# A change to a kernel

A Trainium2 kernel in Tile. Each change is traced through the code before it is run; then its result is given, and at the end why.

## The kernel

This version passes the check below. Parts that the changes do not touch are left out, as marked.

~~~python
import heapq
from contextlib import ExitStack
import concourse.bass as bass
import concourse.tile as tile
from concourse import bass_isa, mybir
from concourse._compat import with_exitstack
from concourse.masks import make_identity
F32 = mybir.dt.float32
BF16 = mybir.dt.bfloat16
U32 = mybir.dt.uint32
AF = mybir.ActivationFunctionType
ALU = mybir.AluOpType
AX = mybir.AxisListType
P = 128
C = 256
NK = C // P
TOK = 4096
NT = TOK // P
CH = 4
NCHUNK = NT // CH
CW = CH * P
G = 32
GC = C // G
ROW = 64
CODES = 1024
CK = 32
HEADS = 4
DH = 32
URGENT = 3000
LAG1, LEN1 = 0.06, 0.7
LAGR = 0.03
# ... lines 32 to 37 stand in the diff
    tc: tile.TileContext,
    x, xT, emb, emb_rows, wf, bf, wg, bg, wh, bh,
    w1, b1, w2, b2, w3, b3,
    w_qkv, w_out, b_out, gamma, beta,
    out,
):
    nc = tc.nc
    nb = x.shape[0]
    ctx.enter_context(nc.allow_non_contiguous_dma(reason="small weight vectors"))
# ... lines 47 to 53 stand in the diff
    wts = ctx.enter_context(tc.tile_pool(name="wts", bufs=1))
    small = ctx.enter_context(tc.tile_pool(name="small", bufs=2))
    dram = ctx.enter_context(tc.tile_pool(name="dram", bufs=2, space=bass.MemoryType.DRAM))
    ps_m = ctx.enter_context(tc.tile_pool(name="ps_m", bufs=4, space=bass.MemoryType.PSUM))
    ps_w = ctx.enter_context(tc.tile_pool(name="ps_w", bufs=2, space=bass.MemoryType.PSUM))
    def bank(name):
        return ps_m.tile([P, 512], F32, tag="pm", name=name)
    def wide(name):
        return ps_w.tile([P, 1024], F32, tag="pw", name=name)
    ident = const.tile([P, P], F32, name="ident")
    make_identity(nc, ident)
    def blocks(name, size, value):
        t = const.tile([P, P], F32, name=name)
# ... lines 67 to 70 left out
            out=v, in_=v, compare_op=ALU.is_ge, fill=0.0, base=0,
            pattern=[[-size, n], [0, size]], channel_multiplier=1,
        )
        nc.gpsimd.affine_select(
            out=v, in_=v, compare_op=ALU.is_ge, fill=0.0, base=size - 1,
            pattern=[[size, n], [0, size]], channel_multiplier=-1,
        )
        return t
    gmat = blocks("gmat", GC, 1.0 / GC)
    ngmat = const.tile([P, P], F32, name="ngmat")
    nc.vector.tensor_scalar(ngmat, gmat, -1.0, None, ALU.mult)
    dmat = const.tile([P, P], F32, name="dmat")
    nc.vector.tensor_tensor(dmat, ident, gmat, ALU.subtract)
    hmask = blocks("hmask", DH, 1.0)
    neg_mat = s1p.tile([P, P], F32, tag="t4", name="neg_mat", bufs=5)
    nc.vector.memset(neg_mat, -1.0)
    neg32 = const.tile([P, 32], F32, name="neg32")
    nc.vector.memset(neg32, -1.0)
    half = const.tile([P, 1], F32, name="half")
# ... lines 90 to 95 stand in the diff
    ones3 = const.tile([P, P], BF16, name="ones3")
    nc.gpsimd.memset(ones3, 0.0)
    nc.gpsimd.memset(ones3[0:PARTS, :], 1.0)
    below = const.tile([P, PARTS - 1], F32, name="below")
    nc.gpsimd.memset(below, 1.0)
    nc.gpsimd.affine_select(
# ... lines 102 to 104 left out
    def row_tile(name):
        t = const.tile([P, 2, C], BF16, name=name)
        nc.gpsimd.memset(t, 0.0)
        return t
    h_row, qv_row, x_row = row_tile("h_row"), row_tile("qv_row"), row_tile("x_row")
    def put_row(dst, v, weight, tag, plus=None):
        v3 = small.tile([P, NK, PARTS], F32, tag="v3", name=f"v3_{tag}")
        nc.scalar.copy(v3, v.unsqueeze(2).to_broadcast([P, NK, PARTS]))
        pb = bank(f"prow_{tag}")
        weight(pb[:PARTS, :C], v3, plus)
        row = small.tile([PARTS, C], F32, tag="prow", name=f"row_{tag}", bufs=1)
        nc.scalar.copy(row, pb[:PARTS, :C])
        for n in range(PARTS - 1):
            top = small.tile([PARTS, C], BF16, tag="ptop", name=f"top_{tag}_{n}", bufs=1)
            nc.gpsimd.tensor_copy(top, row)
            off = small.tile([PARTS, C], F32, tag="poff", name=f"off_{tag}_{n}", bufs=1)
            nc.gpsimd.tensor_tensor(off, top, below[0:PARTS, n : n + 1].to_broadcast([PARTS, C]), ALU.mult)
            nc.gpsimd.tensor_tensor(row, row, off, ALU.subtract)
        nc.gpsimd.tensor_copy(dst[0:PARTS, :, :], row.unsqueeze(1).to_broadcast([PARTS, 2, C]))
    def by_weight(w):
        def make(out, v3, plus):
            for k in range(NK):
                nc.tensor.matmul(
                    out, lhsT=v3[:, k, :], rhs=w[:, k, :], start=(k == 0), stop=(plus is None and k == NK - 1),
                    skip_group_check=True,
                )
            for k in range(NK if plus is not None else 0):
                nc.tensor.matmul(
                    out[:, k * P : (k + 1) * P], lhsT=plus[:, k, :], rhs=ident, start=False, stop=(k == NK - 1),
# ... lines 134 to 136 left out
    def by_identity(out, v3, plus):
        for k in range(NK):
            nc.tensor.matmul(out[:, k * P : (k + 1) * P], lhsT=v3[:, k, :], rhs=ident, start=True, stop=True)
    e_raw = s2p.tile([P, NK, CODES], F32, tag="x0b", name="e_raw", bufs=2)
# ... lines 141 to 143 left out
    e_sq = s2p.tile([P, NK, CODES], F32, tag="x2b", name="e_sq", bufs=2)
# ... lines 145 to 158 left out
    gam = s3p.tile([P, C], F32, tag="v2", name="gam", bufs=4)
# ... lines 160 to 170 left out
    bo2 = centred(b_out.rearrange("(o n) -> o n", o=1).to_broadcast([P, C]), "bo2")
    nc.vector.tensor_scalar(bo2, bo2, float(DH ** 0.5 / HEADS), None, ALU.mult)
    bfg = const.tile([P, 1], F32, name="bfg")
    for n, v in enumerate((bf, bf, bg, bg)):
        nc.scalar.dma_start(out=bfg[n * CK : (n + 1) * CK, :], in_=v.rearrange("(n o) -> n o", o=1))
    bh3 = const.tile([P, NK, PARTS], F32, name="bh3")
    for n in range(PARTS):
        nc.scalar.dma_start(out=bh3[:, :, n], in_=bh.rearrange("(k p) -> p k", p=P))
    one = const.tile([P, 1], F32, name="one")
    nc.vector.memset(one, 1.0)
    bet = const.tile([P, NK], F32, name="bet")
    nc.scalar.dma_start(out=bet, in_=beta.rearrange("(k p) -> p k", p=P))
    wrow_raw = const.tile([P, NK, 4], F32, name="wrow_raw")
    for n, w in enumerate((w1, w2, w3)):
        nc.scalar.dma_start(out=wrow_raw[:, :, n : n + 1], in_=w.rearrange("(k p o) -> p k o", p=P, o=1))
    wrow_n = const.tile([P, NK, P], F32, name="wrow_n")
    nc.vector.memset(wrow_n, 0.0)
    brow = const.tile([P, 1], F32, name="brow")
    nc.vector.memset(brow, 0.0)
    for n, bias in enumerate((b1, b2, b3)):
        for j in range(4):
            col = 32 * j + n
            nc.scalar.dma_start(out=brow[col : col + 1, :], in_=bias.rearrange("(n o) -> n o", o=1))
    attn = []
    for n in range(2):
        t = const.tile([P, CH, P], F32, name=f"attn_{n}")
        nc.vector.memset(t, 0.0)
        attn.append(t)
    m8s = []
    for n in range(4):
        t = const.tile([P, 8], F32, name=f"m8_{n}")
        nc.vector.memset(t, 3.0e38)
        m8s.append(t)
    def stats_tile(kind, name):
        return small.tile([P, NK, NCHUNK, 6], F32, tag=f"gn_st{kind}", name=name, bufs=1)
    def chunk_stats(st, xt, ch):
        for k in range(NK):
            nc.vector.bn_stats(st[:, k, ch, :], xt[:, k, :])
    def gn_finish(st, kind, b):
        tag = f"{kind}_{b}"
        mv = small.tile([P, NK, 2], F32, tag="gn_mv", name=f"mv_{tag}")
        for k in range(NK):
            nc.vector.bn_aggr(mv[:, k, :], st[:, k, :, :].rearrange("p c s -> p (c s)"))
        mean = mv[:, :, 0]
        pg = bank(f"pg_{tag}")
        nc.tensor.matmul(pg[:, 0:NK], lhsT=dmat, rhs=mean, start=True, stop=True)
        nc.tensor.matmul(pg[:, NK : 2 * NK], lhsT=ngmat, rhs=mean, start=True, stop=True)
        d2 = small.tile([P, NK], F32, tag="gn_d", name=f"d_{tag}")
        nc.scalar.activation(d2, pg[:, 0:NK], AF.Square)
        pv = bank(f"pv_{tag}")
        nc.tensor.matmul(pv[:, 0:NK], lhsT=gmat, rhs=mv[:, :, 1], start=True, stop=False)
        nc.tensor.matmul(pv[:, 0:NK], lhsT=gmat, rhs=d2, start=False, stop=True)
        scale = small.tile([P, NK], F32, tag=f"gn_s{kind}", name=f"s_{tag}", bufs=3)
        nc.scalar.activation(scale, pv[:, 0:NK], AF.Identity, bias=eps5)
        nmean = small.tile([P, NK], F32, tag=f"gn_nm{kind}", name=f"nm_{tag}", bufs=3)
        nc.scalar.copy(nmean, pg[:, NK : 2 * NK])
        nc.gpsimd.tensor_tensor(scale, scale, mhalf[:, 0:NK], ALU.pow)
        nbias = small.tile([P, NK], F32, tag=f"gn_nb{kind}", name=f"nb_{tag}", bufs=3)
        nc.gpsimd.tensor_tensor(nbias, nmean, scale, ALU.mult)
        return scale, nmean, nbias
    def scaled(t, scale, engine):
        for k in range(NK):
            v = t[:, k]
            if engine is nc.scalar:
                nc.scalar.activation(v, v, AF.Copy, scale=scale[:, k : k + 1])
            else:
                engine.tensor_scalar(v, v, scale[:, k : k + 1], None, ALU.mult)
    norm0 = {}
    def stats0(b):
# ... lines 240 to 242 left out
        for ch in range(NCHUNK):
            xt = xb.tile([P, NK, CW], F32, tag="xb", name=f"xs_{tag}_{ch}")
            nc.sync.dma_start(out=xt, in_=src[:, :, ch * CW : (ch + 1) * CW])
            chunk_stats(st, xt, ch)
            yield 1.5
        with tc.high_priority(offset=URGENT):
            norm0[b] = gn_finish(st, "n0", b)
        yield 2
    x1_d, norm1 = {}, {}
    def stage1(b):
        tag = f"s1_{b}"
        scale, _, nbias = norm0.pop(b)
        src = xT[b].rearrange("(k p) n -> p k n", p=P)
        tok = x[b].rearrange("(t p) c -> p t c", p=P)
        xt, xc, xn, nx2, pxt = {}, {}, {}, {}, {}
        def load(ch):
            xt[ch] = xa.tile([P, NK, CW], F32, tag="xa", name=f"xt_{tag}_{ch}")
            nc.sync.dma_start(out=xt[ch], in_=src[:, :, ch * CW : (ch + 1) * CW])
        def tokens(ch):
            xc[ch] = s1p.tile([P, CH, C], F32, tag="xc", name=f"xc_{tag}_{ch}")
            nc.sync.dma_start(out=xc[ch], in_=tok[:, ch * CH : (ch + 1) * CH, :])
        def norm(ch):
            xn[ch] = s1p.tile([P, NK, CW], F32, tag="xn", name=f"xn_{tag}_{ch}")
            sq = s1p.tile([P, NK, CW], F32, tag="t4", name=f"sq_{tag}_{ch}", bufs=5)
            for k in range(NK):
                nc.scalar.activation(
                    xn[ch][:, k, :], xt[ch][:, k, :], AF.Identity, bias=nbias[:, k : k + 1], scale=scale[:, k : k + 1]
                )
                nc.scalar.activation(
                    sq[:, k, :], xt[ch][:, k, :], AF.Square, bias=nbias[:, k : k + 1], scale=scale[:, k : k + 1]
                )
            px = bank(f"px_{tag}_{ch}")
            for t in range(CH):
                for k in range(NK):
                    nc.tensor.matmul(
                        px[32 * t : 32 * t + 32, :P], lhsT=neg32, rhs=sq[:, k, t * P : (t + 1) * P],
                        start=(k == 0), stop=(k == NK - 1),
                    )
            xrow = small.tile([P, P], F32, tag="xrow", name=f"xrow_{tag}_{ch}", bufs=1)
            nc.scalar.copy(xrow, px[:, :P])
            pxt[ch] = bank(f"pxt_{tag}_{ch}")
            nc.tensor.transpose(pxt[ch][:, :P], xrow, ident)
        def norm_rows(ch):
            px = pxt.pop(ch)
            nx2[ch] = small.tile([P, CH], F32, tag="x2", name=f"nx2_{tag}_{ch}")
            nc.vector.tensor_copy(nx2[ch], px[:, :P].rearrange("p (t n) -> p t n", n=32)[:, :, 0])
        st1 = stats_tile(1, f"st1_{tag}")
        x1_d[b] = []
        def back(ch):
            for k in range(NK):
                pt = bank(f"pt_{tag}_{ch}_{k}")
                for t in range(CH):
                    nc.tensor.transpose(
                        pt[:, t * P : (t + 1) * P], xc[ch][:, t, k * P : (k + 1) * P], ident
                    )
# ... lines 298 to 304 stand in the diff
        norm(0)
        norm_rows(0)
        tokens(0)
        yield 4
        for ch in range(NCHUNK):
            for t in range(CH):
                T = ch * CH + t
                nn = s1p.tile([P, CODES], F32, tag="t4", name=f"nn_{tag}_{T}", bufs=5)
                nc.scalar.activation(nn, ne2, AF.Identity, bias=nx2[ch][:, t : t + 1])
                pd = wide(f"pd_{tag}_{T}")
                for hf in range(2):
                    cols = slice(hf * 512, (hf + 1) * 512)
                    for k in range(NK):
                        nc.tensor.matmul(
                            pd[:, cols], lhsT=xn[ch][:, k, t * P : (t + 1) * P], rhs=e2[:, k, cols],
                            start=(k == 0), stop=(k == NK - 1),
                        )
                nd = s1p.tile([P, CODES], F32, tag="t4", name=f"nd_{tag}_{T}", bufs=5)
                m8 = m8s[T % 4]
                nc.vector.tensor_tensor_reduce(
                    out=nd, in0=pd, in1=nn, scale=1.0, scalar=-3.0e38, op0=ALU.add, op1=ALU.max,
                    accum_out=m8[:, 0:1],
                )
                i8 = small.tile([P, 8], U32, tag="i8", name=f"i8_{tag}_{T}", bufs=4)
                nc.vector.max_index(i8, m8, nd)
                nc.gpsimd.indirect_dma_start(
                    out=xc[ch][:, t, :], out_offset=None,
                    in_=emb_rows, in_offset=bass.IndirectOffsetOnAxis(ap=i8[:, 0:1], axis=0),
                    compute_op=ALU.add,
                )
                yield 4
                if t == 1:
                    if ch + 1 < NCHUNK:
                        norm(ch + 1)
                        yield 2
                if t == 2:
                    if ch + 1 < NCHUNK:
                        norm_rows(ch + 1)
# ... lines 343 to 348 stand in the diff
                        load(ch + 2)
        back(NCHUNK - 1)
        with tc.high_priority(offset=URGENT):
            norm1[b] = gn_finish(st1, "n1", b)
        yield 3
    x2_d, norm2 = {}, {}
    def layer1(b):
        tag = f"l1_{b}"
        scale, nmean, _ = norm1.pop(b)
        x1 = x1_d.pop(b)
        wfg_n = wts.tile([P, NK, 2 * CK], F32, tag="wfg_n", name=f"wfg_{tag}")
        load_wfg(wfg_n)
        wh_n = wts.tile([P, NK, C], F32, tag="wh_n", name=f"wh_{tag}")
        nc.sync.dma_start(out=wh_n, in_=wh.rearrange("(k p) n -> p k n", p=P))
        xt = {}
        def load(ch):
            xt[ch] = xm.tile([P, NK, CW], F32, tag="xm", name=f"xt_{tag}_{ch}")
            nc.sync.dma_start(out=xt[ch], in_=x1[ch])
        load(0)
        load(1)
        with tc.high_priority(offset=URGENT):
            scaled(wfg_n, scale, nc.scalar)
            scaled(wh_n, scale, nc.vector)
            pb = bank(f"pb_{tag}")
            for n in range(4):
                for k in range(NK):
                    nc.tensor.matmul(
                        pb[n * CK : (n + 1) * CK, 0:1], lhsT=wfg_n[:, k, (n // 2) * CK : (n // 2 + 1) * CK],
                        rhs=nmean[:, k : k + 1], start=(k == 0), stop=(k == NK - 1),
                    )
            bfg_n = small.tile([P, 1], F32, tag="bfg_n", name=f"bfg_{tag}")
            nc.scalar.activation(bfg_n, pb[:, 0:1], AF.Identity, bias=bfg)
            put_row(h_row, nmean, by_weight(wh_n), f"h_{tag}", plus=bh3)
        yield 5
        hs = {}
        st2 = stats_tile(2, f"st2_{tag}")
        def attend(ch):
            X = xt[ch]
            pfg = bank(f"pfg_{tag}_{ch}")
            HW = CW // 2
            for k in range(NK):
                for n in range(4):
                    nc.tensor.matmul(
                        pfg[n * CK : (n + 1) * CK, :HW], lhsT=wfg_n[:, k, (n // 2) * CK : (n // 2 + 1) * CK],
                        rhs=X[:, k, (n % 2) * HW : (n % 2 + 1) * HW], start=(k == 0), stop=(k == NK - 1),
                    )
            fg = s1p.tile([2 * CK, 2, HW], F32, tag="t4", name=f"fg_{tag}_{ch}", bufs=5)
            for n in range(2):
                part = slice(2 * n * CK, 2 * (n + 1) * CK)
                nc.scalar.activation(fg[:, n, :], pfg[part, :HW], AF.Identity, bias=bfg_n[part, :])
            ph = wide(f"ph_{tag}_{ch}").rearrange("p (t c) -> p t c", c=C)
            for t in range(CH):
                for k in range(NK):
                    nc.tensor.matmul(
                        ph[:, t, :], lhsT=X[:, k, t * P : (t + 1) * P], rhs=wh_n[:, k, :],
                        start=(t % 2 == 0 and k == 0), stop=False, skip_group_check=True,
                    )
                if t % 2 == 1:
                    nc.tensor.matmul(
                        ph[:, t - 1 : t + 1, :], lhsT=ones3, rhs=h_row, start=False, stop=True, skip_group_check=True
# ... lines 409 to 414 stand in the diff
                part = slice(n * CK, (n + 1) * CK)
                for t in range(2):
                    cols = slice(t * P, (t + 1) * P)
                    nc.tensor.matmul(psc[:, t, :], lhsT=fg[part, 1, cols], rhs=fg[part, 0, cols], start=True, stop=True)
                for r in range(2):
                    rows = slice(r * ROW, (r + 1) * ROW)
                    nc.scalar.activation(at[rows, 2 * n : 2 * n + 2, rows], psc[rows, 0:2, rows], AF.Tanh, scale=0.5)
            for r in range(2):
                rows = slice(r * ROW, (r + 1) * ROW)
                nc.scalar.activation(at[rows, :, rows], at[rows, :, rows], AF.Identity, scale=0.5, bias=half[rows, :])
        x2_d[b] = []
        def mix(ch):
            at = attn[ch % 2]
            po = wide(f"po_{tag}_{ch}").rearrange("p (k n) -> p k n", k=NK)
            for t in range(CH):
                for k in range(NK):
                    nc.tensor.matmul(
                        po[:, k, t * P : (t + 1) * P], lhsT=hs[ch][:, t, k * P : (k + 1) * P], rhs=at[:, t, :],
                        start=True, stop=True,
# ... lines 434 to 452 stand in the diff
    gates_d, rows_d = {}, {}
    def rows2(b):
        tag = f"r2_{b}"
        scale, nmean, _ = norm2[b]
        with tc.high_priority(offset=URGENT):
            pb = bank(f"pbr_{tag}")
            for k in range(NK):
                nc.scalar.activation(
                    wrow_n[:, k, :].rearrange("p (j n) -> p j n", n=32)[:, :, 0:3],
                    wrow_raw[:, k : k + 1, 0:3].to_broadcast([P, 4, 3]), AF.Copy, scale=scale[:, k : k + 1],
                )
            for k in range(NK):
                nc.tensor.matmul(
                    pb[:, 0:1], lhsT=wrow_n[:, k, :], rhs=nmean[:, k : k + 1], start=(k == 0), stop=(k == NK - 1)
                )
            brow_n = small.tile([P, 1], F32, tag="brow_n", name=f"brow_{tag}")
            nc.scalar.activation(brow_n, pb[:, 0:1], AF.Identity, bias=brow)
        x01 = small.tile([P, NT, 2], F32, tag="x01", name=f"x01_{tag}", bufs=3)
        rd = dram.tile([3, 2, 4, CW], F32, tag="rows", name=f"rows_{tag}", bufs=3)
        for h in range(2):
            pr = bank(f"pr_{tag}_{h}")
            for j in range(4):
                xt = xb.tile([P, NK, CW], F32, tag="xb", name=f"xr_{tag}_{h}_{j}")
                nc.sync.dma_start(out=xt, in_=x2_d[b][4 * h + j])
                part = slice(32 * j, 32 * j + 32)
                for k in range(NK):
                    nc.tensor.matmul(
                        pr[part, :], lhsT=wrow_n[:, k, part], rhs=xt[:, k, :], start=(k == 0), stop=(k == NK - 1)
                    )
# ... lines 482 to 489 stand in the diff
            nc.vector.tensor_copy(
                x01[:, 16 * h : 16 * h + 16, :].rearrange("p (j t) n -> p j t n", t=CH),
# ... lines 492 to 502 stand in the diff
        ab = small.tile([P, 2], F32, tag="ab", name=f"ab_{tag}", bufs=1)
        nc.gpsimd.partition_all_reduce(ab, ext, P, bass_isa.ReduceOp.max)
        nmax = small.tile([P, NT], F32, tag="nmax", name=f"nmax_{tag}", bufs=1)
        nc.vector.tensor_scalar(nmax, x01[:, :, 1], ab[:, 0:1], -1.0, ALU.mult, ALU.mult)
# ... lines 507 to 550 stand in the diff
        scale, nmean, _ = norm2.pop(b)
        gd, x2 = gates_d.pop(b), x2_d.pop(b)
        st3 = stats_tile(3, f"st3_{tag}")
        xm_ = small.tile([P, NK], F32, tag="xm", name=f"xm_{tag}")
# ... lines 555 to 561 stand in the diff
                out=gb,
                in_=gd[ch * CH : (ch + 1) * CH, :].rearrange("t p -> (t p)").rearrange("(o n) -> o n", o=1)
                .to_broadcast([P, CW]),
            )
            for k in range(NK):
                u = s3p.tile([P, CW], F32, tag="u2", name=f"u_{tag}_{ch}_{k}")
                nc.scalar.activation(u, gb, AF.Identity, bias=one, scale=scale[:, k : k + 1])
                nc.vector.scalar_tensor_tensor(
# ... lines 570 to 579 stand in the diff
        yield 2
    def stage3(b):
        tag = f"s3_{b}"
        dst = out[b].rearrange("(t p) c -> p t c", p=P)
        x3 = x3_d.pop(b)
        scale, nmean, xm_ = norm3.pop(b)
        wk_n = wts.tile([P, NK, P], F32, tag="wk_n", name=f"wk_{tag}")
        nc.sync.dma_start(out=wk_n, in_=w_src[:, :, 1, :])
# ... lines 588 to 594 stand in the diff
            put_row(qv_row, nmean, by_weight(wqv_n), f"qv_{tag}")
        yield 4
        nkm = small.tile([P, NCHUNK], F32, tag="nkm", name=f"nkm_{tag}")
        ks = small.tile([P, NCHUNK], F32, tag="ks", name=f"ks_{tag}")
        al = small.tile([P, NCHUNK], F32, tag="al", name=f"al_{tag}")
        ksum = small.tile([P, 1], F32, tag="ksum", name=f"ksum_{tag}")
        ctxa = wts.tile([P, P], F32, tag="ctxa", name=f"ctx_{tag}")
        qvs, qTs = {}, []
        def queries(ch):
            qv = qvs.pop(ch)
            pq = bank(f"pq_{tag}_{ch}")
            for t in range(CH):
                nc.tensor.transpose(pq[:, t * P : (t + 1) * P], qv[:, t, 0, :], ident)
# ... lines 608 to 614 stand in the diff
            nc.sync.dma_start(out=xt, in_=x3[ch])
            pk = bank(f"pk_{tag}_{ch}")
            for k in range(NK):
                nc.tensor.matmul(pk, lhsT=wk_n[:, k, :], rhs=xt[:, k, :], start=(k == 0), stop=(k == NK - 1))
            now = nkm[:, ch : ch + 1]
# ... lines 620 to 626 stand in the diff
            if ch > 0:
                nc.gpsimd.tensor_tensor(ksum, ksum, al[:, ch : ch + 1], ALU.mult)
                nc.gpsimd.tensor_tensor(ksum, ksum, ks[:, ch : ch + 1], ALU.add)
            else:
                nc.gpsimd.tensor_copy(ksum, ks[:, 0:1])
            qv = s3p.tile([P, CH, 2, P], F32, tag="u4", name=f"qv_{tag}_{ch}")
            qvs[ch] = qv
            for pr in range(CH // 2):
                pqv = bank(f"pqv_{tag}_{ch}_{pr}").rearrange("p (j n) -> p j n", j=2)
                for j in range(2):
                    t = 2 * pr + j
                    for k in range(NK):
                        nc.tensor.matmul(
                            pqv[:, j, :], lhsT=xt[:, k, t * P : (t + 1) * P], rhs=wqv_n[:, k, :],
                            start=(j == 0 and k == 0), stop=False, skip_group_check=True,
# ... lines 642 to 653 stand in the diff
            qm = small.tile([P, CH, HEADS], F32, tag="qm", name=f"qm_{tag}_{ch}")
            nc.vector.tensor_reduce(qm, q4, AX.X, ALU.max)
            nc.gpsimd.tensor_tensor(q4, q4, qm.unsqueeze(3).to_broadcast([P, CH, HEADS, DH]), ALU.subtract)
            nc.scalar.activation(qv[:, :, 0, :], qv[:, :, 0, :], AF.Exp)
            qd = small.tile([P, CH, HEADS], F32, tag="qd", name=f"qd_{tag}_{ch}")
            nc.vector.tensor_reduce(qd, q4, AX.X, ALU.add)
            nc.vector.reciprocal(qd, qd)
            nc.gpsimd.tensor_tensor(q4, q4, qd.unsqueeze(3).to_broadcast([P, CH, HEADS, DH]), ALU.mult)
            pc = bank(f"pc_{tag}_{ch}")
            for t in range(CH):
                nc.tensor.matmul(pc[:, :P], lhsT=ek[:, t, :], rhs=qv[:, t, 1, :], start=(t == 0), stop=(t == CH - 1))
            if ch > 0:
                nc.vector.scalar_tensor_tensor(
                    ctxa, ctxa, al[:, ch : ch + 1], pc[:, :P], op0=ALU.mult, op1=ALU.add
# ... lines 668 to 670 left out
            yield 5
        queries(NCHUNK - 1)
        rk = small.tile([P, 1], F32, tag="rk", name=f"rk_{tag}")
        nc.vector.reciprocal(rk, ksum)
        with tc.high_priority(offset=URGENT):
            pt = bank(f"pct_{tag}")
            nc.tensor.transpose(pt[:, :P], ctxa, ident)
            ctx_bd = wts.tile([P, P], F32, tag="ctx_bd", name=f"ctxbd_{tag}")
            nc.vector.tensor_tensor(ctx_bd, pt[:, :P], hmask, ALU.mult)
            pw = bank(f"pw_{tag}")
            nc.tensor.matmul(pw, lhsT=ctx_bd, rhs=wo2, start=True, stop=True)
            wctx = wts.tile([P, 2, C], F32, tag="wctx", name=f"wctx_{tag}")
# ... lines 683 to 725 stand in the diff
        free[stage] = start + length
        tasks.append((start, length, gen, total))
        return start + length
    for b in range(nb):
        left = nb - 1 - b
# ... lines 731 to 741 stand in the diff
    heapq.heapify(queue)
    while queue:
        now, n = heapq.heappop(queue)
        _, length, gen, total = tasks[n]
        step = next(gen, None)
        if step is not None:
            heapq.heappush(queue, (now + length * step / total, n))
# ... lines 749 to 752 left out
):
    import numpy as np
    import concourse.bacc as bacc
    from concourse.bass_utils import run_bass_kernel_spmd
    x = np.asarray(x)
    emb = np.asarray(L0_conv_embeddings)
    given = [
        ("x", x.reshape(x.shape[0], TOK, C)),
        ("xT", x.reshape(x.shape[0], TOK, C).transpose(0, 2, 1)),
        ("emb", emb),
        ("emb_rows", emb.T),
# ... lines 764 to 772 left out
    for name, a in given:
        a = np.ascontiguousarray(a)
        arrays[f"in_{name}"] = a
        args.append(nc.dram_tensor(f"in_{name}", a.shape, mybir.dt.from_np(a.dtype), kind="ExternalInput").ap())
    o = nc.dram_tensor("out_0", (x.shape[0], TOK, C), F32, kind="ExternalOutput").ap()
# ... lines 778 to 781 left out
~~~

## The check

Each version is built for the chip and then run in the instruction-level simulator with its race detector on. The run must end, and the outputs must be finite and agree with the reference within bounds. A version can fail by a data race, a semaphore race, a deadlock, NaN or inf, wrong values, a read of memory that it has not written, or a refusal by the build. The simulator fills memory that was never written with NaN and refuses most reads of bytes that still belong to an earlier tile. Tile gives a tile its slot at its first write; tiles of one tag take their slots in the order in which the code first writes them, while other ready work may be reordered; a deadlock over slots is found when the kernel is built.

## Change 1, to the kernel above

~~~diff
--- before.py
+++ after.py
@@ -32,6 +32,7 @@
 LAG2 = 0.17
 LAG3, LENG = 0.06, 0.8
 LAG4 = 0.04
+LEN3 = {0: 0.4, 1: 0.33, 2: 0.37}
 @with_exitstack
 def kernel_body(
     ctx: ExitStack,
@@ -47,7 +48,8 @@
     const = ctx.enter_context(tc.tile_pool(name="const", bufs=1))
     xa = ctx.enter_context(tc.tile_pool(name="xa", bufs=3))
     xm = ctx.enter_context(tc.tile_pool(name="xm", bufs=3))
-    xb = ctx.enter_context(tc.tile_pool(name="xb", bufs=5))
+    xb = ctx.enter_context(tc.tile_pool(name="xb", bufs=3))
+    xg = ctx.enter_context(tc.tile_pool(name="xg", bufs=2))
     s1p = ctx.enter_context(tc.tile_pool(name="s1p", bufs=2))
     s2p = ctx.enter_context(tc.tile_pool(name="s2p", bufs=1))
     s3p = ctx.enter_context(tc.tile_pool(name="s3p", bufs=2))
@@ -90,6 +92,8 @@
     nc.vector.memset(half, 0.5)
     mhalf = const.tile([P, 4], F32, name="mhalf")
     nc.vector.memset(mhalf, -0.5)
+    eps3 = const.tile([P, 1], F32, name="eps3")
+    nc.vector.memset(eps3, 1e-3)
     eps5 = const.tile([P, 1], F32, name="eps5")
     nc.vector.memset(eps5, 1e-5)
     PARTS = 3
@@ -298,7 +302,7 @@
                 nc.scalar.copy(xt[ch][:, k, :], pt)
             chunk_stats(st1, xt[ch], ch)
             d = dram.tile([P, NK, CW], F32, tag=f"x1_{ch}", name=f"x1_{tag}_{ch}")
-            nc.sync.dma_start(out=d, in_=xt.pop(ch))
+            nc.scalar.dma_start(out=d, in_=xt.pop(ch))
             x1_d[b].append(d)
         load(0)
         load(1)
@@ -343,6 +347,7 @@
                     if ch > 0:
                         back(ch - 1)
                         yield 2
+                if t == 3:
                     if ch + 1 < NCHUNK:
                         tokens(ch + 1)
                     if ch + 2 < NCHUNK:
@@ -409,6 +414,7 @@
                     )
             hs[ch] = s1p.tile([P, CH, C], F32, tag="h", name=f"h_{tag}_{ch}")
             nc.scalar.copy(hs[ch], ph)
+            yield 5
             at = attn[ch % 2]
             for n in range(2):
                 psc = bank(f"psc_{tag}_{ch}_{n}").rearrange("p (t i) -> p t i", i=P)
@@ -434,19 +440,23 @@
                     )
             nc.vector.tensor_tensor(xt[ch], po, xt[ch], ALU.add)
             chunk_stats(st2, xt[ch], ch)
-            d = dram.tile([P, NK, CW], F32, tag=f"x2_{ch}", name=f"x2_{tag}_{ch}", bufs=4)
-            nc.sync.dma_start(out=d, in_=xt[ch])
-            x2_d[b].append(d)
             if ch + 2 < NCHUNK:
                 load(ch + 2)
-        attend(0)
-        yield 6
+        def store(ch):
+            d = dram.tile([P, NK, CW], F32, tag=f"x2_{ch}", name=f"x2_{tag}_{ch}", bufs=4)
+            nc.sync.dma_start(out=d, in_=xt.pop(ch))
+            x2_d[b].append(d)
+        yield from attend(0)
+        yield 2
         for ch in range(NCHUNK):
+            if ch > 0:
+                store(ch - 1)
             if ch + 1 < NCHUNK:
-                attend(ch + 1)
-                yield 6
+                yield from attend(ch + 1)
+                yield 2
             mix(ch)
-            yield 4
+            yield 3
+        store(NCHUNK - 1)
         with tc.high_priority(offset=URGENT):
             norm2[b] = gn_finish(st2, "n2", b)
         yield 2
@@ -482,8 +492,7 @@
             rows = s1p.tile([P, CW], F32, tag="t4", name=f"rows_{tag}_{h}", bufs=5)
             nc.scalar.activation(rows, pr, AF.Identity, bias=brow_n)
             for n in range(3):
-                for j in range(4):
-                    nc.sync.dma_start(out=rd[n : n + 1, h, j, :], in_=rows[32 * j + n : 32 * j + n + 1, :])
+                nc.scalar.dma_start(out=rd[n, h], in_=rows[n : n + 97 : 32, :])
             pt = bank(f"prt_{tag}_{h}")
             for t in range(CH):
                 nc.tensor.transpose(pt[:, t * P : (t + 1) * P], rows[:, t * P : (t + 1) * P], ident)
@@ -492,11 +501,18 @@
                 pt.rearrange("p (t j n) -> p j t n", j=4, n=32)[:, :, :, 0:2],
             )
             yield 4
-        rows_d[b] = x01, rd
-    def stage2(b):
+        rows_d[b] = x01, rd, [spread_rows(rd, b, 0)]
+    def spread_rows(rd, b, h):
+        x0b = s2p.tile([P, TOK // 2], F32, tag="x0b", name=f"x0b_{b}_{h}", bufs=2)
+        x2b = s2p.tile([P, TOK // 2], F32, tag="x2b", name=f"x2b_{b}_{h}", bufs=2)
+        for dst, n in ((x0b, 0), (x2b, 2)):
+            nc.sync.dma_start(
+                out=dst, in_=rd[n : n + 1, h, :, :].rearrange("o j n -> o (j n)").to_broadcast([P, TOK // 2])
+            )
+        return x0b, x2b
+    def stage2(b, parts=1):
         tag = f"s2_{b}"
-        HT = TOK // 2
-        x01, rd = rows_d.pop(b)
+        x01, rd, halves = rows_d.pop(b)
         ext = small.tile([P, 2], F32, tag="ext", name=f"ext_{tag}", bufs=1)
         nc.vector.tensor_reduce(ext[:, 0:1], x01[:, :, 0], AX.X, ALU.max)
         nc.vector.tensor_reduce(ext[:, 1:2], x01[:, :, 0], AX.X, ALU.min, negate=True)
@@ -507,44 +523,45 @@
         nc.vector.scalar_tensor_tensor(nmax, x01[:, :, 1], ab[:, 1:2], nmax, op0=ALU.mult, op1=ALU.min)
         den = small.tile([P, 2, NT], F32, tag="den", name=f"den_{tag}", bufs=1)
         num = small.tile([P, 2, NT], F32, tag="num", name=f"num_{tag}", bufs=1)
-        halves = []
-        for h in range(2):
-            x0b = s2p.tile([P, HT], F32, tag="x0b", name=f"x0b_{tag}_{h}", bufs=2)
-            x2b = s2p.tile([P, HT], F32, tag="x2b", name=f"x2b_{tag}_{h}", bufs=2)
-            for dst, n in ((x0b, 0), (x2b, 2)):
-                nc.sync.dma_start(
-                    out=dst, in_=rd[n : n + 1, h, :, :].rearrange("o j n -> o (j n)").to_broadcast([P, HT])
-                )
-            halves.append((x0b, x2b))
+        halves.append(spread_rows(rd, b, 1))
+        gd = dram.tile([NT, P], F32, tag="gate", name=f"gd_{tag}")
+        gates_d[b] = gd
         yield 2
-        for h, (x0b, x2b) in enumerate(halves):
-            for T in range(NT):
-                ex = s2p.tile([P, HT], F32, tag="ex", name=f"ex_{tag}_{h}_{T}", bufs=2)
-                nc.scalar.activation(
-                    ex, x0b, AF.Exp, bias=nmax[:, T : T + 1], scale=x01[:, T, 1:2], accum_out=den[:, h, T : T + 1]
-                )
-                nc.vector.tensor_tensor_reduce(
-                    out=ex, in0=ex, in1=x2b, scale=1.0, scalar=0.0, op0=ALU.mult, op1=ALU.add,
-                    accum_out=num[:, h, T : T + 1],
-                )
-                yield 2.4
-        gate = small.tile([P, NT], F32, tag="gate", name=f"gate_{tag}", bufs=1)
-        nc.vector.tensor_tensor(gate, den[:, 0, :], den[:, 1, :], ALU.add)
-        nc.vector.reciprocal(gate, gate)
-        nsum = small.tile([P, NT], F32, tag="nsum", name=f"nsum_{tag}", bufs=1)
-        nc.vector.tensor_tensor(nsum, num[:, 0, :], num[:, 1, :], ALU.add)
-        nc.vector.tensor_tensor(gate, gate, nsum, ALU.mult)
-        nc.scalar.activation(gate, gate, AF.Exp, scale=-1.0)
-        nc.vector.tensor_scalar(gate, gate, 1.0, None, ALU.add)
-        nc.vector.reciprocal(gate, gate)
-        pg = bank(f"pgt_{tag}")
-        nc.tensor.transpose(pg[:NT, :P], gate, ident)
-        grow = small.tile([NT, P], F32, tag="grow", name=f"grow_{tag}")
-        nc.vector.tensor_copy(grow, pg[:NT, :P])
-        gd = dram.tile([NT, P], F32, tag="gate", name=f"gd_{tag}")
-        nc.sync.dma_start(out=gd, in_=grow)
-        gates_d[b] = gd
-        yield 4
+        rest = gate2(b) if parts > 1 else None
+        for part in range(parts):
+            those = range(part * NT // parts, (part + 1) * NT // parts)
+            for h, (x0b, x2b) in enumerate(halves):
+                for T in those:
+                    ex = s2p.tile([P, TOK // 2], F32, tag="ex", name=f"ex_{tag}_{h}_{T}", bufs=2)
+                    nc.scalar.activation(
+                        ex, x0b, AF.Exp, bias=nmax[:, T : T + 1], scale=x01[:, T, 1:2], accum_out=den[:, h, T : T + 1]
+                    )
+                    nc.vector.tensor_tensor_reduce(
+                        out=ex, in0=ex, in1=x2b, scale=1.0, scalar=0.0, op0=ALU.mult, op1=ALU.add,
+                        accum_out=num[:, h, T : T + 1],
+                    )
+                    yield 2.4
+            n = len(those)
+            cols = slice(those[0], those[0] + n)
+            gate = small.tile([P, NT], F32, tag="gate", name=f"gate_{tag}_{part}", bufs=1)[:, 0:n]
+            nc.vector.tensor_tensor(gate, den[:, 0, cols], den[:, 1, cols], ALU.add)
+            nc.vector.reciprocal(gate, gate)
+            nsum = small.tile([P, NT], F32, tag="nsum", name=f"nsum_{tag}_{part}", bufs=1)[:, 0:n]
+            nc.vector.tensor_tensor(nsum, num[:, 0, cols], num[:, 1, cols], ALU.add)
+            nc.vector.tensor_tensor(gate, gate, nsum, ALU.mult)
+            nc.scalar.activation(gate, gate, AF.Exp, scale=-1.0)
+            nc.vector.tensor_scalar(gate, gate, 1.0, None, ALU.add)
+            nc.vector.reciprocal(gate, gate)
+            pg = bank(f"pgt_{tag}_{part}")
+            nc.tensor.transpose(pg[:n, :P], gate, ident)
+            grow = small.tile([NT, P], F32, tag="grow", name=f"grow_{tag}_{part}")
+            nc.scalar.copy(grow[:n, :], pg[:n, :P])
+            nc.scalar.dma_start(out=gd[cols, :], in_=grow[:n, :])
+            yield 2
+            if rest is not None:
+                yield next(rest)
+        if rest is not None:
+            yield from rest
     x3_d, norm3 = {}, {}
     def gate2(b):
         tag = f"g2_{b}"
@@ -555,7 +572,7 @@
         nc.gpsimd.tensor_tensor(xm_, bet, nmean, ALU.subtract)
         x3 = []
         for ch in range(NCHUNK):
-            xt = xb.tile([P, NK, CW], F32, tag="xb", name=f"xg_{tag}_{ch}")
+            xt = xg.tile([P, NK, CW], F32, tag="xg", name=f"xg_{tag}_{ch}")
             nc.sync.dma_start(out=xt, in_=x2[ch])
             gb = s3p.tile([P, CW], F32, tag="gb", name=f"gb_{tag}_{ch}", bufs=1)
             nc.sync.dma_start(
@@ -570,10 +587,10 @@
                     xt[:, k, :], xt[:, k, :], nmean[:, k : k + 1], u, op0=ALU.add, op1=ALU.mult
                 )
             chunk_stats(st3, xt, ch)
+            yield 4
             d = dram.tile([P, NK, CW], F32, tag=f"x3_{ch}", name=f"x3_{tag}_{ch}", bufs=3)
             nc.sync.dma_start(out=d, in_=xt)
             x3.append(d)
-            yield 4
         with tc.high_priority(offset=URGENT):
             scale, nmean, _ = gn_finish(st3, "n3", b)
         x3_d[b], norm3[b] = x3, (scale, nmean, xm_)
@@ -588,7 +605,6 @@
         wqv_n = wts.tile([P, NK, 2 * P], F32, tag="wqv_n", name=f"wqv_{tag}")
         nc.sync.dma_start(out=wqv_n[:, :, 0:P], in_=w_src[:, :, 0, :])
         nc.sync.dma_start(out=wqv_n[:, :, P:], in_=w_src[:, :, 2, :])
-        put_row(x_row, xm_, by_identity, f"x_{tag}")
         with tc.high_priority(offset=URGENT):
             scaled(wk_n, scale, nc.scalar)
             scaled(wqv_n, scale, nc.vector)
@@ -608,7 +624,7 @@
             qT = s3p.tile([P, CW], F32, tag="v2", name=f"qT_{tag}_{ch}", bufs=4)
             nc.scalar.activation(qT, pq, AF.Copy, scale=float(DH ** -0.5))
             qd_ = dram.tile([P, CW], F32, tag=f"qT_{ch}", name=f"qd_{tag}_{ch}")
-            nc.sync.dma_start(out=qd_, in_=qT)
+            nc.scalar.dma_start(out=qd_, in_=qT)
             qTs.append(qd_)
         for ch in range(NCHUNK):
             xt = xb.tile([P, NK, CW], F32, tag="xb", name=f"xk_{tag}_{ch}")
@@ -620,7 +636,7 @@
             nc.vector.tensor_reduce(now, pk, AX.X, ALU.max, negate=True)
             if ch > 0:
                 last = nkm[:, ch - 1 : ch]
-                nc.gpsimd.tensor_scalar(now, now, last, None, ALU.min)
+                nc.vector.tensor_scalar(now, now, last, None, ALU.min)
                 nc.scalar.activation(al[:, ch : ch + 1], last, AF.Exp, scale=-1.0, bias=now)
             kx = s3p.tile([P, CW], F32, tag="v2", name=f"kx_{tag}_{ch}", bufs=4)
             nc.scalar.activation(kx, pk, AF.Exp, bias=now, accum_out=ks[:, ch : ch + 1])
@@ -642,12 +658,14 @@
                         )
                 nc.tensor.matmul(pqv, lhsT=ones3, rhs=qv_row, start=False, stop=True, skip_group_check=True)
                 nc.scalar.copy(qv[:, 2 * pr : 2 * pr + 2, :, :].rearrange("p j s n -> p j (s n)"), pqv)
+            if ch == 0:
+                put_row(x_row, xm_, by_identity, f"x_{tag}")
+            yield 5
             pkt = bank(f"pkt_{tag}_{ch}")
             for t in range(CH):
                 nc.tensor.transpose(pkt[:, t * P : (t + 1) * P], kx[:, t * P : (t + 1) * P], ident)
             ek = s3p.tile([P, CH, P], F32, tag="v2", name=f"ek_{tag}_{ch}", bufs=4)
             nc.scalar.copy(ek.rearrange("p t d -> p (t d)"), pkt)
-            yield 5
             if ch > 0:
                 queries(ch - 1)
             q4 = qv[:, :, 0, :].rearrange("p t (h d) -> p t h d", d=DH)
@@ -683,43 +701,67 @@
             nc.vector.scalar_tensor_tensor(
                 wctx, pw.rearrange("p (s c) -> p s c", s=2), rk, bo2, op0=ALU.mult, op1=ALU.add
             )
+            pw = bank(f"pwt_{tag}")
+            for k in range(NK):
+                nc.tensor.transpose(pw[:, k * P : (k + 1) * P], wctx[:, 0, k * P : (k + 1) * P], ident)
+            wT = wts.tile([P, NK, P], F32, tag="wT", name=f"wT_{tag}")
+            nc.scalar.copy(wT.rearrange("p k d -> p (k d)"), pw[:, : NK * P])
+            pw = bank(f"pgr_{tag}")
+            for k in range(NK):
+                nc.tensor.matmul(pw[:, :P], lhsT=wT[:, k, :], rhs=wT[:, k, :], start=(k == 0), stop=(k == NK - 1))
+            gram = wts.tile([P, P], F32, tag="gram", name=f"gram_{tag}")
+            nc.scalar.activation(gram, pw[:, :P], AF.Copy, scale=1.0 / C)
         yield 4
+        qs, prods, rss = {}, {}, {}
+        def form(ch):
+            qs[ch] = s3p.tile([P, CW], F32, tag="qo", name=f"qo_{tag}_{ch}")
+            nc.sync.dma_start(out=qs[ch], in_=qTs[ch])
+            pz = bank(f"pz_{tag}_{ch}")
+            nc.tensor.matmul(pz, lhsT=gram, rhs=qs[ch], start=True, stop=True)
+            prods[ch] = s3p.tile([P, CW], F32, tag="v2", name=f"qz_{tag}_{ch}", bufs=4)
+            nc.vector.tensor_tensor(prods[ch], pz, qs[ch], ALU.mult)
+        def variance(ch):
+            prod = prods.pop(ch)
+            pv = bank(f"pvr_{tag}_{ch}")
+            for t in range(CH):
+                nc.tensor.matmul(pv[:, t : t + 1], lhsT=prod[:, t * P : (t + 1) * P], rhs=one, start=True, stop=True)
+            rss[ch] = small.tile([P, CH], F32, tag="ln_rs", name=f"lrs_{tag}_{ch}")
+            nc.scalar.activation(rss[ch], pv[:, 0:CH], AF.Identity, bias=eps3)
+            nc.gpsimd.tensor_tensor(rss[ch], rss[ch], mhalf, ALU.pow)
+        form(0)
+        yield 3
+        variance(0)
+        yield 3
+        before = None
         for ch in range(NCHUNK):
             xt = xb.tile([P, NK, CW], F32, tag="xb", name=f"xo_{tag}_{ch}")
             nc.sync.dma_start(out=xt, in_=x3[ch])
-            qT = s3p.tile([P, CW], F32, tag="qo", name=f"qo_{tag}_{ch}")
-            nc.sync.dma_start(out=qT, in_=qTs[ch])
+            qT, rs = qs.pop(ch), rss.pop(ch)
             y = s3p.tile([P, CH, C], F32, tag="u4", name=f"y_{tag}_{ch}")
             for pr in range(2):
-                ss = small.tile([P, 2], F32, tag="ln_ss", name=f"lss_{tag}_{ch}_{pr}")
-                pos = []
-                for j in range(2):
-                    t = 2 * pr + j
-                    po = bank(f"po_{tag}_{ch}_{t}").rearrange("p (s c) -> p s c", s=2)
-                    nc.tensor.matmul(po, lhsT=qT[:, t * P : (t + 1) * P], rhs=wctx, start=True, stop=True)
-                    nc.scalar.activation(po[:, 0, :], po[:, 0, :], AF.Square, accum_out=ss[:, j : j + 1])
-                    pos.append(po)
-                rs = small.tile([P, 2], F32, tag="ln_rs", name=f"lrs_{tag}_{ch}_{pr}")
-                nc.gpsimd.tensor_scalar(rs, ss, 1.0 / C, 1e-3, ALU.mult, ALU.add)
-                nc.gpsimd.tensor_tensor(rs, rs, mhalf[:, 0:2], ALU.pow)
+                po = bank(f"po_{tag}_{ch}_{pr}").rearrange("p (j c) -> p j c", c=C)
                 px = bank(f"pxo_{tag}_{ch}_{pr}").rearrange("p (j c) -> p j c", c=C)
                 for j in range(2):
                     t = 2 * pr + j
+                    nc.tensor.matmul(
+                        po[:, j, :], lhsT=qT[:, t * P : (t + 1) * P], rhs=wctx[:, 1, :], start=True, stop=True
+                    )
+                    nc.scalar.activation(y[:, t, :], po[:, j, :], AF.Copy, scale=rs[:, t : t + 1])
                     for k in range(NK):
                         nc.tensor.matmul(
                             px[:, j, k * P : (k + 1) * P], lhsT=xt[:, k, t * P : (t + 1) * P], rhs=ident,
                             is_transpose=True, start=(j == 0 and k == 0), stop=False, skip_group_check=True,
                         )
                 nc.tensor.matmul(px, lhsT=ones3, rhs=x_row, start=False, stop=True, skip_group_check=True)
-                xs = s3p.tile([P, 2, C], F32, tag="v2", name=f"xs_{tag}_{ch}_{pr}", bufs=4)
-                nc.scalar.copy(xs, px)
-                for j in range(2):
-                    t = 2 * pr + j
-                    nc.vector.scalar_tensor_tensor(
-                        y[:, t, :], pos[j][:, 1, :], rs[:, j : j + 1], xs[:, j, :], op0=ALU.mult, op1=ALU.add
-                    )
+                two = y[:, 2 * pr : 2 * pr + 2, :]
+                nc.vector.tensor_tensor(two, px, two, ALU.add)
+                if pr == 0 and before is not None:
+                    nc.sync.dma_start(out=dst[:, (ch - 1) * CH : ch * CH, :], in_=before)
+                if ch + 1 < NCHUNK:
+                    (form, variance)[pr](ch + 1)
                 yield 3
-            nc.sync.dma_start(out=dst[:, ch * CH : (ch + 1) * CH, :], in_=y)
+            before = y
+        nc.sync.dma_start(out=dst[:, TOK // P - CH :, :], in_=before)
     tasks, free = [], {}
     def task(stage, ready, length, gen, total):
         start = max(ready, free.get(stage, 0.0))
@@ -731,11 +773,14 @@
         if b > 0:
             tasks.append((b - 0.7, 0.5, stats0(b), 14))
         task("search", b, 1.0, stage1(b), 160)
-        end = task("layer1", b + 1 + LAG1, LEN1 if left and b else 0.35, layer1(b), 90)
+        end = task("layer1", b + 1 + LAG1, LEN1 if left and b else 0.35, layer1(b), 88)
         task("rows", end + LAGR, 0.1, rows2(b), 8)
-        end = task("exps", end + LAG2, 1.0 if left else 0.6, stage2(b), 160)
-        end = task("gate", end + LAG3, 0.15 if left < 2 else LENG, gate2(b), 36)
-        task("layer3", end + LAG4, (0.5, 0.7)[left] if left < 2 else 1.0, stage3(b), 140)
+        if left:
+            end = task("exps", end + LAG2, 1.0, stage2(b), 160)
+            end = task("gate", end + LAG3, 0.15 if left == 1 else LENG, gate2(b), 36)
+        else:
+            end = task("exps", end + LAG2, 0.65, stage2(b, NCHUNK), 200)
+        task("layer3", end + LAG4, LEN3.get(left, 1.0), stage3(b), 160)
     for _ in stats0(0):
         pass
     queue = [(start, n) for n, (start, _, _, _) in enumerate(tasks)]
~~~

### Trace

1. Hunks in order.
- `LEN3`, task lengths: pacing of the generators, so program order.
- `xb` 5→3 slots, new `xg` with 2; `eps3` const.
- `back`: x1 store moves to the ACT queue; `tokens`/`load` move from `t == 2` to `t == 3` (tags `xc`, `xa`).
- `layer1`: `attend` becomes a generator; x2 store deferred into `store` (tag `xm`, 3 slots).
- `rows2`: one DMA from `rows[n : n + 97 : 32, :]`; `spread_rows` half 0 moves into `rows2` (`x0b`, `x2b`, 2 slots).
- `stage2(parts)`: gate per part, `gd[cols, :]`, `gate2` interleaved.
- `gate2`: tag `xg`, yield before the x3 store.
- `stage3`: `put_row(x_row)` moved; queue/engine moves; `kx` held over a yield; new `wT`, `gram`, `form`, `variance`; new output loop (`pm`, `qo`, `v2`, `ln_rs`, `u4`).

2. SBUF: `xb` drops 2×4 KiB, `xg` adds 2×4 KiB. `wT` adds 1 KiB, `gram` 512 B. The growth is about 1.5 KiB and the total cannot be formed from the printed lines.

3. `stage1`. At chunk ch, `back(ch-1)` runs at t=2 and stores and pops `xt[ch-1]`; `load(ch+2)` follows at t=3. At ch=1, live tiles are xt1, xt2, with xt0 released, so xt3 fits in 3 slots. `tokens(ch+1)` reuses the slot of `xc[ch-1]`, whose last reader `back` is earlier. At ch=7 neither runs, and `back(7)` follows the loop.

4. `layer1`, `xm` with 3 slots. Does deferring the store block a load? `mix(0)` loads xt2 with xt0, xt1 live: 3 slots. ch=1: `store(0)`, `attend(2)`, `mix(1)` loads xt3 into xt0's slot, already stored. ch=5 loads xt7 after `store(4)`. `store(7)` closes. `h` has 2 slots: `hs[ch+1]` and `hs[ch]`. The yield follows `nc.scalar.copy(hs[ch], ph)`, so no wide PSUM tile is held across it.

5. Strided DMA. `rows[n : n + 97 : 32]` for n=0 gives partitions 0,32,64,96; for n=2, 2,34,66,98. Four rows match `rd[n, h]` of shape [4, CW], and j keeps its meaning. The Trainium skill (DMA: Bandwidth & Descriptors) says the partition comes from dim 0 and warns of later dims stepping partitions; here the step is on dim 0. The one-row-step rule of the SBUF page is for compute engines. Whether the builder accepts a step of 32 partitions is not shown and stays an open risk.

6. Timeline for the data dependencies. For middle b: layer1 spans b+1.06 to b+1.76, and its yields sum to 5+7+7×10+3+2=87 of 88. `rows2` starts at b+1.79 and `stage2` at b+1.93 or later. `rows_d[b]` is set on the third `next`, at start+0.1 = b+1.89, before b+1.93. For short layer1 (0.35) the same offsets 0.03, 0.13, 0.17 hold, unless `free["rows"]` delays it, which needs a rows task ending later than this layer1's end; layer1 tasks are serial and at least 0.35 long, so it does not.

7. `x0b` slots. Can the early `spread_rows(rd, b, 0)` deadlock? It needs the slot of half 0 of b-1. For a middle batch, `stage2(b-1)` runs from about b+0.93 to b+1.93, with half 0 read in the first 32 steps, ending near b+1.42. The spread at b+1.89 comes later. For the last batch L, layer1 ends at L+1.41, the spread is issued at L+1.54, and half 0 of L-1 is last read near L+0.93+(2+76.8)/160 = L+1.42, still earlier. For b=0 and 1: `stage2(0)` starts at 1.58, and the spread of b=1 is at 2.89. Half 1 is allocated at the start of `stage2(b)`, which `free["exps"]` puts after the previous 157.6/160 run. Both halves live together for parts=8 fill the 2 slots exactly.

8. `stage2(b, 8)`. part 0: `those`=0..3, both halves write `den[:, h, 0:4]`, the gate goes to `gd[0:4]`, then `next(rest)` runs `gate2`'s head. It pops `gates_d[b]`, set before the yield, and chunk 0 reads `gd[0:4]`, just written. part 7 writes `gd[28:32]` and chunk 7 reads it. `gate2` yields once per chunk, so the 8 `next` calls all succeed, then `yield from rest` stores x3 chunk 7 and finishes. Yields: 2+8×(19.2+2+4)=203.6, so the last step falls at 0.65×203.6/200=0.662 after the start, where `norm3[b]` is set. `stage3` starts at 0.65+0.04=0.69 or later. `norm2.pop(b)` comes after `rows2` has read it.

9. `xg`, 2 slots. Chunk ch+1 is loaded after the store of ch in program order, so one `gate2` holds one tile across a yield. For the last batch, `gate2(L-1)` (0.06 to 0.21 after exps start) overlaps `gate2(L)` (first step near 0.075): two tiles, two slots. Each store precedes that generator's next load. `gb` (1 slot) is written and read inside one step. `st3` has `bufs=1` under tag `gn_st3`, and this is the next suspicion.

10. `gn_st3`. Let S be the end of exps(L-1), about L+1.93; exps(L) is ready at L+1.58 and starts at S. `gate2(L-1)` starts at S+0.06, with steps every 0.15×4/36=0.0167; chunk 7 is at S+0.177 and `gn_finish` at S+0.193. `gate2(L)` chunk 0 comes after 2+19.2+2=23.2 units, at S+0.075. Its `bn_stats(st[:, k, 0, :], …)` is the first write of `st3_g2_L`, after `st3_g2_{L-1}` was first written at S+0.06, and it must wait for the release after `bn_aggr` of L-1.

11. Does that wait close a cycle? `xg` tiles are first written in the order A0 (L-1), B0 (L), A1 at S+0.077, A2. B0 holds one slot until its stats and store. A1..A7 rotate through the other slot, each released by its own store. B1 is written at 23.2+4+21.2=48.4 units, S+0.157, between A5 (S+0.143) and A6 (S+0.160). B1 takes the free slot. Its release needs `chunk_stats` into `st3_g2_L`, which waits for `bn_aggr` of L-1. That needs A6 and A7, and A6 needs an `xg` slot, both now held by B0 and B1. In-order first writes forbid A6 from passing B1. B0 is also read by its `bn_stats`, so it cannot release. The cycle is closed.

12. Is S as assumed? With nb=2: exps(0) ends at 2.58; layer1(1) ends at 2.41, so exps(1) is ready at 2.58=S. With larger nb, `free` gives S. The overlap holds for any nb≥2. The batch size is not printed; `LEN3` keys 0, 1, 2 point to several batches.

13. Remaining places. PSUM `px`, `po` and `pz`/`pv` number at most 3 of 4 banks. `qo` and `ln_rs` hold ch and ch+1 in 2 slots. `u4` holds `y` and `before`. The DVE ops read one PSUM input each. `gram`=W·Wᵀ/C gives qᵀGq, the mean square of `q·wctx[:,0]`, matching the old variance. `x_row` is rewritten at chunk 0, and layer3 tasks are serial.

14. Weighing. The `gn_st3`/`xg` cycle of step 11 follows from program order alone for nb≥2 and is found at build. The strided DMA refusal is only possible. The forecast is a deadlock over slots.

Verdict before the run: it deadlocks (chance of passing: 12 in 100).

### Result

The version was refused by the build.

~~~text
ValueError: Not enough space for pool "small" with 9.5625 kb per partition, max_allocated=0 in MemoryType.SB. There was 8.5 kb per partition left
  Pool allocated at kernel.py:57
  line 824, in kernel: kernel_body(tc, *args, o)
~~~

## Trying a fix

Pool `small` needs 9.5625 KiB per partition and 8.5 are left, so 1.0625 KiB are missing. Change 1 added to `wts`, allocated before it, `wT` (2 × 128 × 4 B = 1 KiB) and `gram` (512 B). Step 2 counted that growth but had no total. Both need no slot of their own: `wk_n` is last read in chunk 7, before `wT` of the same shape, and `ctx_bd` before `gram`. Each next user of either tag is in a later, serial `stage3`. Sharing these tags returns 1.5 KiB without shrinking a rotating buffer. That leaves 0.4375 KiB. Of it, 384 B pay for a second `gn_st3` slot, which opens the cycle of steps 10 and 11: B0 and B1 hold both `xg` slots, waiting for statistics whose slot A6 and A7 must release.

~~~diff
--- before.py
+++ after.py
@@ -207,5 +207,5 @@
         m8s.append(t)
     def stats_tile(kind, name):
-        return small.tile([P, NK, NCHUNK, 6], F32, tag=f"gn_st{kind}", name=name, bufs=1)
+        return small.tile([P, NK, NCHUNK, 6], F32, tag=f"gn_st{kind}", name=name, bufs=2 if kind == 3 else 1)
     def chunk_stats(st, xt, ch):
         for k in range(NK):
@@ -705,10 +705,10 @@
             for k in range(NK):
                 nc.tensor.transpose(pw[:, k * P : (k + 1) * P], wctx[:, 0, k * P : (k + 1) * P], ident)
-            wT = wts.tile([P, NK, P], F32, tag="wT", name=f"wT_{tag}")
+            wT = wts.tile([P, NK, P], F32, tag="wk_n", name=f"wT_{tag}")
             nc.scalar.copy(wT.rearrange("p k d -> p (k d)"), pw[:, : NK * P])
             pw = bank(f"pgr_{tag}")
             for k in range(NK):
                 nc.tensor.matmul(pw[:, :P], lhsT=wT[:, k, :], rhs=wT[:, k, :], start=(k == 0), stop=(k == NK - 1))
-            gram = wts.tile([P, P], F32, tag="gram", name=f"gram_{tag}")
+            gram = wts.tile([P, P], F32, tag="ctx_bd", name=f"gram_{tag}")
             nc.scalar.activation(gram, pw[:, :P], AF.Copy, scale=1.0 / C)
         yield 4
~~~

After the patch 10.0 KiB are left for a `small` of 9.9375 KiB, so the pools fit with 64 B over. The shared tags follow program order inside `stage3`, and `gate2` of the last two batches no longer waits for one statistics slot, so `xg` keeps rotating. The margin is thin if the message rounds. The stepped-partition DMA in `rows2` and values in the new variance path remain untested. These risks are moderate; a pass is more likely than not. Chance of passing: 80 in 100.

The patched version passed the check.

The run confirms that the pools now fit and that the shared tags give right values; the patched version was not run on a chip. The patch cures the fault. It gives up some overlap: the next `wk_n` load and `ctx_bd` write wait for the last uses of `wT` and `gram`. No run tried the shared tags without the second `gn_st3` slot, so the need for that slot is unproven. `wctx`, as large as `wqv_n`, could share that tag too.

## Why change 1 failed

The deciding rule comes from the message: all SBUF pools open at the same time must together fit in one partition, and the pool that the build names is only the one at which the sum overflows. Before the change only spare room of roughly 0.4 KiB protected these lines. The move of `xb` slots to `xg` cancels, and `eps3` and the dropped `ln_ss` shift only tens of bytes.

On a chip. The build refuses this version, so no program exists and nothing reaches a chip.

The trace in hindsight. Step 2 counted the growth correctly, then stopped: "the total cannot be formed from the printed lines". It went on as if about 1.5 KiB were free, without adding up.

The printed tiles give, in KiB: `xa`, `xm`, `xb`, `xg` 44; `s1p` 44; `s2p` 48; `s3p` 26; `wts` 10; the larger `const` tiles about 10.9. The uses of `e2`, `ne2`, `wo2` and `bo2` imply about 16 more. That is about 199 before `small`, against the roughly 208 KiB usable stated in the Trainium skill (SBUF — State Buffer). It leaves about 9 KiB for all of `small`, whose tags, read from the printed lines with each tile rounded up to 32 B and a `gn_st` tile assumed for `stats0`, already come to about 9.5 KiB. Setup tiles borrowing the tags `t4`, `x0b` and `v2` also pointed to a full SBUF.

Step 14 ranked only the slot cycle and the strided DMA, leaving space out. The arithmetic of steps 10 and 11 recounts correctly, but no run tested that cycle: the first build stopped earlier, over space, and the patched version already has the second `gn_st3` slot. The strided DMA of step 5 stands unchanged in the patched version, which built and passed, so that open risk is settled for the check.

To carry over. When a change adds SBUF tiles to a kernel whose pools already near 208 KiB per partition, add up bytes times slots for every tag, inferring unprinted shapes from their uses, even if the growth is only a KiB or two. Rank that sum beside any fault found in the schedule.
